# A change to a kernel

A Trainium2 kernel in raw Bass. Each change is traced through the code before it is run; then its result is given, and at the end why.

## The inputs

From the reference program:

~~~python
kernel_name = 'mk_adaln_d2_jaxref_r8_1da97c'
~~~

The reference program's inputs, by name, type and shape:

~~~text
L0_attn_x: float32 [8, 256, 128]
L0_attn_Wq: float32 [128, 128]
L0_attn_bq: float32 [128]
L0_attn_Wk: float32 [128, 128]
L0_attn_bk: float32 [128]
L0_attn_Wv: float32 [128, 128]
L0_attn_bv: float32 [128]
L0_attn_Wo: float32 [128, 128]
L0_attn_bo: float32 [128]
L0_ffn_router_w: float32 [16, 128]
L0_ffn_gate_up_proj: float32 [16, 128, 256]
L0_ffn_down_proj: float32 [16, 128, 128]
L0_ffn_shared_gate_w: float32 [512, 128]
L0_ffn_shared_up_w: float32 [512, 128]
L0_ffn_shared_down_w: float32 [128, 512]
L0_c: float32 [8, 128]
L0_wmod: float32 [128, 768]
L1_attn_W_Q: float32 [128, 128]
L1_attn_W_K: float32 [128, 128]
L1_attn_W_V: float32 [128, 128]
L1_attn_W_O: float32 [128, 128]
L1_ffn_w_gate: float32 [352, 128]
L1_ffn_w_up: float32 [352, 128]
L1_ffn_w_down: float32 [128, 352]
L1_c: float32 [8, 128]
L1_wmod: float32 [128, 768]
~~~

## The kernel

This version passes the check below. Parts that the changes do not touch are left out, as marked.

~~~python
from contextlib import ExitStack
import concourse.bass as bass
from concourse import mybir
ALU = mybir.AluOpType
ACT = mybir.ActivationFunctionType
AX_X = mybir.AxisListType.X
F32 = mybir.dt.float32
BF16 = mybir.dt.bfloat16
I32 = mybir.dt.int32
U32 = mybir.dt.uint32
ds = bass.ds
P = 128
NB, SEQ = 8, 256
TPB = SEQ // P
NT = NB * TPB
TOK = NB * SEQ
H, DH = 16, 8
HH = H // 2
# ... lines 19 to 22 left out
KNAT = 96
BLK = 32
NBLK = SEQ // BLK
# ... lines 26 to 29 left out
E, F = 16, 128
SF = 512
FT = SF // P
CAP = 32
SLOTS = CAP * P
W1 = 352
QB = 16
W1B = W1 // QB
ARENA = 25200
MAGIC = 1.5 * 2.0 ** 23
SA, CA, GA, SB, CB, GB = range(6)
def build(nc, x_in, ct_in, wmod_in, wattn0_in, bcol_in, brow_in, wattn1_in, router_in, wsh_in, wshd_in,
          wgu_in, wdn_in, ffn_up_in, ffn_down_in, out, stop=None, probe=None):
    with ExitStack() as ctx:
        def sb(name, shape, dt=F32):
            return ctx.enter_context(nc.sbuf_tensor(name, shape, dt))
        def sem(name):
            return ctx.enter_context(nc.semaphore(name))
# ... lines 48 to 50 left out
        bc = sb("bc", [P, NB, 4, P])
# ... lines 52 to 58 left out
        ident = sb("ident", [P, P])
# ... lines 60 to 68 left out
        w_gu = weights[:, 1552:1552 + 2 * E * F].rearrange("p (n f) -> p n f", n=E)
        w_dn = weights[:, 5648:5648 + E * F].rearrange("p (n e) -> p n e", n=E)
        zeros = sb("zeros", [P, 512])
        arena = sb("arena", [P, ARENA])
        class Region:
            def __init__(self):
                self.at = 0
            def take(self, n, dt=F32):
                words = n if dt in (F32, I32, U32) else (n + 1) // 2
                a = arena[:, self.at:self.at + words]
                self.at += words
                assert self.at <= ARENA, self.at
                return a if dt == F32 else a.bitcast(dt)
        ps = ctx.enter_context(nc.psum_tensor("ps", [P, 8, 512], F32))
# ... lines 83 to 88 left out
        slot_dram = nc.dram_tensor("slots", (SLOTS, P), F32).ap()
        y_dram = nc.dram_tensor("slot_results", (SLOTS, P), F32).ap()
# ... lines 91 to 114 left out
        shT = [r.take(512) for _ in range(FT)]
        sh_silu = [r.take(512) for _ in range(2)]
        et = lambda dt=F32: r.take(E * NT, dt).rearrange("p (e t) -> p e t", e=E)
        logit, is_top, tie, rank_in, total, upto, slot_of, picked = (et() for _ in range(8))
        onehot = et()
        onehotb = et(BF16)
        by_low = r.take(E)
        not_first = et()
        ones_e = r.take(E)
        tri = r.take(P, BF16)
        ones = r.take(P, BF16)
        top, low, score, pos = (r.take(NT) for _ in range(4))
        pos_i = r.take(NT, I32)
        part_tiles, tiles, end, start, start_slot = (r.take(E) for _ in range(5))
        tile_no = r.take(CAP * E).rearrange("p (i e) -> p i e", i=CAP)
        tile_no_i = r.take(CAP * E, I32).rearrange("p (i e) -> p i e", i=CAP)
# ... lines 131 to 137 stand in the diff
            return {**named, **{n + "0": start.get(n, 0) for n in named}}
        s_in = sems("in", "x ct wmod attn bias")
        s_id = sem("ident_made")
        s_half = sem("half_set")
        s_silu = sem("c_silu")
        mod = [sems(f"mod{i}", "spread col_mm col_read bc_mm bc_read done step") for i in range(2)]
        scb = h[:, 0:NB, :]
        ln = [sems("ln", "stat fold root xn xn_free bank_free")]
        for i, xn_end in ((1, NT), (2, 2 * NT + 1), (3, 3 * NT + 1)):
            ln.append(sems("ln", stat=NT * i, fold=7 * i, root=i, xn=xn_end, xn_free=(NB + 2) * ((i + 1) // 2),
                            bank_free=(NB + 2) * ((i + 1) // 2)))
        def act_mod_silu(act):
            act.wait_ge(s_in["ct"], 16)
            act.activation(sc[:], ct[:], ACT.Silu).then_inc(s_silu, 1)
        def dve_mod_spread(dve, L):
# ... lines 153 to 155 left out
            dve.tensor_copy(scb, sc[:, L, :].unsqueeze(2).to_broadcast([P, NB, P])).then_inc(m["spread"], 1)
        def pe_mod(pe, L):
# ... lines 158 to 160 left out
            for n, kind in enumerate((SA, CA)):
                mm = pe.matmul(ps_m[:, n * NB:(n + 1) * NB], wmod[:, L, kind, :], sc[:, L, :], start=True, stop=True)
            mm.then_inc(m["col_mm"], 1)
# ... lines 164 to 168 left out
        def act_mod(act, L):
            m = mod[L]
            if L:
                act.wait_ge(moe["added"], 3)
            act.wait_ge(m["col_mm"], 1)
            act.activation(modc[:, L, SA, :], ps_m[:, 0:NB], ACT.Copy).then_inc(m["col_read"], 1)
            act.activation(modc[:, L, CA, :], ps_m[:, NB:2 * NB], ACT.Copy, bias=1.0).then_inc(m["col_read"], 1)
# ... lines 176 to 191 left out
                dve.scalar_tensor_tensor(t1, g, -1.0, g, ALU.mult, ALU.max).then_inc(m["step"], 1)
                dve.tensor_scalar(t2, g, 0.0, 2.0, ALU.is_ge, ALU.mult).then_inc(m["step"], 1)
                dve.wait_ge(m["step"], n + 2)
                dve.tensor_scalar(t1, t1, 0.25, None, ALU.max).then_inc(m["step"], 1)
                dve.wait_ge(m["step"], n + 3)
                dve.scalar_tensor_tensor(g, t2, 1.0, t1, ALU.subtract, ALU.mult).then_inc(m["step"], 1)
# ... lines 198 to 242 left out
        def act_ln_modulate(act, s, L):
            act.wait_ge(mod[L]["col_read"], 2)
            act.sem_inc(s["bank_free"], 2)
            with act.Fori(0, NB // 2) as i:
                for p in range(2):
                    b = 2 * i + p
                    act.wait_ge(s["xn_free"], s["xn_free0"] + b + 3)
                    act.activation(hT[:, ds(b * SEQ, SEQ)], ps_nat[p][:, 0:SEQ], ACT.Identity,
                                   bias=modc[:, L, SA, ds(b, 1)],
                                   scale=modc[:, L, CA, ds(b, 1)]).then_inc(s["bank_free"], 1)
# ... lines 253 to 302 left out
        def pe_project_v(pe, s, L, src):
            for t in range(NT):
                if t % 4 == 0 and t >= 8:
                    pe.wait_ge(s["v_read"], s["v_read0"] + t // 4 - 1)
                mm = pe.matmul(ps_nat[t // 4 % 2][:, t % 4 * P:(t % 4 + 1) * P], src[:, t * P:(t + 1) * P],
# ... lines 308 to 320 left out
        class Att:
            def __init__(self, L):
                self.L = L
                self.slots = 8 if L == 0 else 4
                self.hs = self.slots // 2
                self.nat = 2 * self.slots
                self.keys = SEQ if L == 0 else P
                if L:
                    return
                self.s = sems("att", "qk_free qk_mm full_free part_free part0 part1 rest1 v_mm v_read "
                                  "nat_mm nat_read max_hi max_lo t_mm exp pv o_read misc_mm misc_read den "
                                  "y_added v_aug v_zero rows_zero consts")
                for n in ("stored", "stack", "rows"):
                    made["att"][n] = [[sem(f"att_{n}{i}{j}") for j in range(2)] for i in range(2)]
                self.s = sems("att", stored=(0, 0))
# ... lines 336 to 341 left out
            def plain(self, n):
                per = self.nat // 4
# ... lines 344 to 367 left out
        def pe_plain(pe, a, b, p, k, n):
# ... lines 369 to 376 left out
            for c, hd in enumerate(heads):
                k0 = 0 if a.L == 0 else qt * P
                mm = pe.matmul(ps_nat[n % 2][:, c * w:(c + 1) * w], stack_q[p][0:KNAT, hd, qt * P:(qt + 1) * P],
                               stack_k[p][0:KNAT, hd, k0:k0 + w], start=True, stop=True)
            mm.then_inc(s["nat_mm"], 1)
        def pe_scores(pe, a, b, p, k, u):
# ... lines 383 to 390 left out
            for c, (hd, kt, q0, nq) in enumerate(units):
                mm = pe.matmul(ps_t[u % 2][:, c * w:(c + 1) * w], stack_k[p][:, hd, kt * P:(kt + 1) * P],
                               stack_q[p][:, hd, q0:q0 + nq], start=True, stop=True)
            mm.then_inc(s["t_mm"], 1)
        def pe_values(pe, a, b, p, u):
# ... lines 396 to 403 left out
            for c, (hd, kt, q0, nq) in enumerate(units):
                jj, cc = divmod(hd - HH * hf, 4)
                mm = pe.matmul(ps_pv[32 * cc:32 * cc + 32, jj * SEQ + q0:jj * SEQ + q0 + nq],
# ... lines 407 to 409 left out
        def pe_max_T(pe, a, b, hf):
# ... lines 411 to 414 left out
            for qt in range(TPB):
                mm = pe.transpose(m_b[0:2 * HH, qt * P:(qt + 1) * P],
                                  mx_hl[hf][:, qt].rearrange("p a h -> p (a h)"), identb[:])
            mm.then_inc(s["misc_mm"], 1)
        def pe_o_T(pe, a, b, hf):
# ... lines 420 to 422 left out
            for qt in range(TPB):
                for jj in range(2):
                    mm = pe.transpose(ps_m[:, (2 * qt + jj) * P:(2 * qt + jj + 1) * P],
                                      o_sb[hf][:, jj * SEQ + qt * P:jj * SEQ + (qt + 1) * P], ident[:])
            mm.then_inc(s["misc_mm"], 1)
        def pe_on_T(pe, a, b):
            s = a.s
            pe.wait_ge(s["misc_read"], s["misc_read0"] + a.misc(b, "on"))
            for qt in range(TPB):
                mm = pe.transpose(ps_m[:, qt * P:(qt + 1) * P], o_nat[:, qt, :], ident[:])
            mm.then_inc(s["misc_mm"], 1)
        def pe_out(pe, a, b):
            s = a.s
            pe.wait_ge(s["misc_read"], s["misc_read0"] + a.misc(b, "wo"))
            for qt in range(TPB):
                mm = pe.matmul(ps_m[:, qt * P:(qt + 1) * P], oT[:, qt * P:(qt + 1) * P], wattn[a.L][:, 3, :],
# ... lines 439 to 482 left out
        def dve_max(dve, a, b, n):
            s = a.s
            hf, qt, heads = a.plain(n)
            per = a.nat // 4
# ... lines 487 to 692 left out
        def sp_iteration(sp, a, b, p, last=False, tail=False):
# ... lines 694 to 700 left out
        def sp_attention(sp, a):
            s = a.s
            for side in range(2):
                for turn in range(2):
                    sp.wait_ge(s["stored"][side][turn], s["stored0"][side] + (96, 160)[side])
            for b in range(2):
                for hf in range(2):
                    sp_stack(sp, a, b, b, hf)
            sp_rows(sp, a, 0, 0, 0)
            sp_iteration(sp, a, 0, 0)
            with sp.Fori(0, (NB - 4) // 2) as i:
                sp_iteration(sp, a, 2 * i + 1, 1)
                sp_iteration(sp, a, 2 * i + 2, 0)
            sp_iteration(sp, a, NB - 3, 1)
            sp_iteration(sp, a, NB - 2, 0, tail=True)
            sp_iteration(sp, a, NB - 1, 1, last=True, tail=True)
# ... lines 717 to 724 stand in the diff
                dve.tensor_scalar(h[:, ds(t, 1), :].rearrange("p a e -> p (a e)"),
                                  x[:, ds(t, 1), :].rearrange("p a e -> p (a e)"),
                                  lnt[:, 1, ds(t, 1)], lnt[:, 7, ds(t, 1)], ALU.subtract, ALU.mult).then_inc(s["xn"], 1)
            dve.wait_ge(s["xn"], s["xn0"] + NT)
            hb = h[:].rearrange("p (b t) e -> p b t e", b=NB)
            spread = lambda kind: bc[:, :, kind, :].unsqueeze(2).to_broadcast([P, NB, TPB, P])
            dve.tensor_tensor(hb, hb, spread(2), ALU.mult).then_inc(s["xn"], 1)
            dve.wait_ge(s["xn"], s["xn0"] + NT + 1)
            dve.tensor_tensor(hb, hb, spread(1), ALU.add).then_inc(ready, 1)
        def pe_h_transpose(pe):
            pe.wait_ge(moe["h_ready"], 1)
            for t in range(NT):
                if t % 4 == 0 and t >= 8:
                    pe.wait_ge(moe["hT"], t // 4 - 1)
                tr = pe.transpose(ps_nat[t // 4 % 2][:, t % 4 * P:(t % 4 + 1) * P], h[:, t, :], ident[:])
                if t % 4 == 3:
                    tr.then_inc(moe["hT_bank"], 1)
        def act_hT_out(act):
            for g in range(4):
                act.wait_ge(moe["hT_bank"], g + 1)
                act.activation(hT[:, g * 512:(g + 1) * 512], ps_nat[g % 2], ACT.Copy).then_inc(moe["hT"], 1)
        def pool_moe_constants(pool):
# ... lines 747 to 751 left out
            pool.iota(tile_no_i, pattern=[[1, CAP], [0, E]], base=0, channel_multiplier=0).then_inc(m["consts"], 1)
            pool.iota(expert[:, 0:E], pattern=[[-1, E]], base=E, channel_multiplier=0).then_inc(m["consts"], 1)
# ... lines 754 to 758 left out
            pool.tensor_copy(by_low, expert[:, 0:E]).then_inc(m["consts"], 1)
        MOE_CONSTS = 10
        def pe_router(pe):
            pe.wait_ge(moe["hT"], 4)
            pe.wait_ge(moe["weights"], 16 * 5)
            for t in range(NT):
                mm = pe.matmul(ps_nat[0][:, t * E:(t + 1) * E], hT[:, t * P:(t + 1) * P], w_router,
                               start=True, stop=True)
            mm.then_inc(moe["logit_mm"], 1)
        def dve_pick(dve):
            m, te = moe, lambda a: a.rearrange("p e t -> p t e")
            dve.wait_ge(m["logit_mm"], 1)
            dve.tensor_copy(te(logit), ps_nat[0][:, 0:NT * E].rearrange("p (t e) -> p t e", t=NT)).then_inc(m["router"], 1)
# ... lines 772 to 782 left out
            dve.tensor_tensor(onehot, weight, low.unsqueeze(1).to_broadcast([P, E, NT]), ALU.is_equal).then_inc(m["router"], 1)
            dve.wait_ge(m["router"], 6)
            dve.tensor_copy(onehotb, onehot).then_inc(m["onehot"], 1)
        def act_score(act):
            act.wait_ge(moe["router"], 2)
            act.activation(score, top, ACT.Sigmoid).then_inc(moe["score"], 1)
        def pe_count(pe):
            pe.wait_ge(moe["onehot"], 1)
            flat = onehotb.rearrange("p e t -> p (e t)")
            pe.matmul(ps_nat[1][:, 0:E * NT], tri, flat, start=True, stop=True)
            pe.matmul(ps_nat[1][:, 256:256 + E * NT], ones, flat, start=True, stop=True).then_inc(moe["count_mm"], 1)
        def dve_scale(dve):
            m = moe
            dve.wait_ge(m["score"], 1)
            dve.tensor_tensor(h_scaled, h[:], score.unsqueeze(2).to_broadcast([P, NT, P]), ALU.mult).then_inc(m["scaled"], 1)
        def dve_slots(dve):
            m = moe
            n = [6]
            def step(ins):
                n[0] += 1
                ins.then_inc(m["router"], 1)
                dve.wait_ge(m["router"], n[0])
# ... lines 805 to 811 left out
            step(dve.tensor_scalar(tiles, part_tiles, MAGIC, MAGIC, ALU.add, ALU.subtract))
            step(dve.tensor_tensor_scan(end, ones_e, tiles, 0.0, ALU.mult, ALU.add))
            step(dve.tensor_tensor(start, end, tiles, ALU.subtract))
            step(dve.tensor_scalar(start_slot, start, float(P), None, ALU.mult))
            step(dve.tensor_tensor(rank_in, v(ps_nat[1][:, 0:256]), upto, ALU.add))
            step(dve.tensor_tensor(rank_in, rank_in, total, ALU.subtract))
            step(dve.tensor_tensor(slot_of, rank_in, start_slot.unsqueeze(2).to_broadcast([P, E, NT]), ALU.add))
            step(dve.tensor_tensor(picked, slot_of, onehot, ALU.mult))
            step(dve.tensor_reduce(pos, picked.rearrange("p e t -> p t e"), AX_X, ALU.add))
            dve.tensor_copy(pos_i, pos).then_inc(m["pos"], 1)
            step(dve.tensor_tensor(past, end.unsqueeze(1).to_broadcast([P, CAP, E]), tile_no, ALU.is_le))
            step(dve.tensor_reduce(expert_f, past, AX_X, ALU.add))
            step(dve.tensor_scalar(expert_c, expert_f, E - 1.0, None, ALU.min))
            dve.tensor_copy(expert, expert_c).then_inc(m["expert"], 1)
        def pool_scatter(pool):
            m = moe
            pool.wait_ge(m["pos"], 1)
            pool.wait_ge(m["scaled"], 1)
            pool.wait_ge(m["zeroed"], 16 * 8)
            for t in range(NT):
                pool.indirect_dma_start(slot_dram, bass.IndirectOffsetOnAxis(ap=pos_i[:, t:t + 1], axis=0),
# ... lines 833 to 840 stand in the diff
        def dve_moe_add(dve):
            m = moe
            dve.wait_ge(m["sh_out"], 5)
            dve.wait_ge(m["gathered"], 16 * NT)
            n = 0
            g4 = gathered.rearrange("p (b t) e -> p b t e", b=NB)
            for out_, a, b_ in ((gathered, gathered, shared),
                                (g4, g4, bc[:, :, 3, :].unsqueeze(2).to_broadcast([P, NB, TPB, P])),
                                (x[:], x[:], gathered)):
                n += 1
                dve.tensor_tensor(out_, a, b_, ALU.mult if n == 2 else ALU.add).then_inc(m["added"], 1)
                dve.wait_ge(m["added"], n)
        def pe_shared(pe):
            m = moe
            pe.sem_inc(m["up_read"], 2)
            pe.sem_inc(m["down_mm"], 1)
            def down(c, f):
                pe.wait_ge(m["sh_act"], 4 * c + f + 1)
                if f == 0:
                    pe.wait_ge(m["sh_out"], c + 1)
                for k in range(4):
                    mm = pe.matmul(ps_pv[:, k * P:(k + 1) * P], shT[f][:, k * P:(k + 1) * P], w_shd[:, f, :],
                                   start=f == 0 and k == 0, stop=f == FT - 1, skip_group_check=True)
                mm.then_inc(m["down_mm"], 1)
            with pe.Fori(0, 4) as c:
                for f in range(FT):
                    pe.wait_ge(m["up_read"], 4 * c + f + 1)
                    for a in range(2):
                        mm = pe.matmul(ps_t[f % 2][:, a * 512:(a + 1) * 512], w_sh[:, a, f * P:(f + 1) * P],
                                       hT[:, ds(512 * c, 512)], start=True, stop=True)
                    mm.then_inc(m["up_mm"], 1)
                    if f:
                        down(c, f - 1)
                down(c, FT - 1)
        def act_shared(act):
            m = moe
            act.sem_inc(m["sh_out"], 1)
            with act.Fori(0, 4) as c:
                for f in range(FT):
                    act.wait_ge(m["up_mm"], 4 * c + f + 1)
                    act.activation(sh_silu[f % 2], ps_t[f % 2][:, 0:512], ACT.Silu).then_inc(m["sh_silu"], 1)
                act.wait_ge(m["down_mm"], 4 * c + 5)
                act.activation(shared[:, ds(4 * c, 4), :], ps_pv.rearrange("p (t e) -> p t e", t=4), ACT.Copy)                   .then_inc(m["sh_out"], 1)
        def dve_shared(dve):
            m = moe
            with dve.Fori(0, 4) as c:
                for f in range(FT):
                    dve.wait_ge(m["sh_silu"], 4 * c + f + 1)
                    dve.wait_ge(m["down_mm"], 4 * c + 1)
# ... lines 890 to 985 stand in the diff
        block_score = sb("block_score", [NBLK, NBLK])
        best8 = sb("best8", [NBLK, 8])
        best_at = sb("best_at", [NBLK, 8], U32)
        h_sel = h[:].rearrange("p t e -> p (t e)")
        def dve_block_sums(dve):
            dve.wait_ge(ln[2]["bank_free"], ln[2]["bank_free0"] + NB + 2)
            dve.tensor_reduce(sums, hT[:].rearrange("p (n k) -> p n k", k=BLK), AX_X, ALU.add).then_inc(sel["sum"], 1)
        def pe_block_qk(pe):
            pe.wait_ge(sel["sum"], 1)
            pe.wait_ge(mod[1]["col_read"], 2)
            for side in range(2):
                mm = pe.matmul(ps_m[:, side * 64:side * 64 + 64], wattn[1][:, side, :], sums, start=True, stop=True)
            mm.then_inc(sel["mm"], 1)
            pe.wait_ge(sel["read"], 1)
            for b in range(NB):
                mm = pe.matmul(ps_m[0:NBLK, 256:256 + NBLK], pooled[:, 0, b, :], pooled[:, 1, b, :],
                               start=b == 0, stop=b == NB - 1)
            mm.then_inc(sel["mm"], 1)
        def dve_select(dve):
            dve.wait_ge(sel["mm"], 1)
            dve.tensor_copy(pooled[:].rearrange("p a b n -> p (a b n)"), ps_m[:, 0:128]).then_inc(sel["read"], 1)
            dve.wait_ge(sel["mm"], 2)
            dve.tensor_copy(block_score[:], ps_m[0:NBLK, 256:256 + NBLK]).then_inc(sel["score"], 1)
            dve.wait_ge(sel["score"], 1)
            dve.max(best8[:], block_score[:]).then_inc(sel["score"], 1)
            dve.wait_ge(sel["score"], 2)
            dve.max_index(best_at[:], best8[:], block_score[:]).then_inc(sel["picked"], 1)
            dve.wait_ge(sel["picked"], 1)
            blocks = lambda a: a.rearrange("p (b i n) -> p b i n", b=NB, i=NBLK)
            for i in range(NBLK):
                best = dve.value_load(best_at[i:i + 1, 0:1], min_val=0, max_val=NBLK - 1)
# ... lines 1017 to 1023 stand in the diff
            o[0] += n
            return weights[:, o[0] - n:o[0]]
        wu_nat = wtake(6 * P).rearrange("p (t k) -> p t k", t=6)
        wd_nat = wtake(W1)
        wuT = wtake(2 * W1)
        wdT = wtake(3 * P).rearrange("p (f e) -> p f e", f=3)
# ... lines 1030 to 1044 stand in the diff
            n = src.shape[-1] // QB
            wide = lambda a: a.unsqueeze(2).to_broadcast([P, n, QB])
            k = n0
            def then(ins):
                nonlocal k
                ins.then_inc(step, 1)
                k = k + 1
                eng.wait_ge(step, k)
            then(eng.tensor_reduce(mx_, blk(src), AX_X, ALU.max, apply_absolute_value=True))
            then(eng.tensor_scalar(scale, mx_, 1.0 / 6.0, 1e-12, ALU.mult, ALU.max))
            then(eng.reciprocal(inv, scale))
            then(eng.scalar_tensor_tensor(blk(norm), blk(src), 1.0 - 2.0 ** -21, wide(inv), ALU.mult, ALU.mult))
            then(eng.tensor_scalar(magic.bitcast(I32), norm.bitcast(I32), 0x7F800000, None, ALU.bitwise_and))
            then(eng.tensor_scalar(magic, magic, 1.0, 1.5 * 2.0 ** 22, ALU.max, ALU.mult))
            then(eng.tensor_tensor(norm, norm, magic, ALU.add))
            then(eng.tensor_tensor(norm, norm, magic, ALU.subtract))
            if out_ is None:
                return None
            return eng.tensor_tensor(blk(out_), blk(norm), wide(scale), ALU.mult)
        def sp_ffn_weights(sp):
            sp.wait_ge(moe["y"], CAP)
            sp.dma_start(wu_nat[:, 0:5, :], ffn_up_in[0:5 * P, :].rearrange("(t p) k -> p t k", p=P)).then_inc(ffn["loaded"], 16)
            sp.dma_start(wu_nat[:, 5, :], ffn_up_in[2 * W1 - P:2 * W1, :]).then_inc(ffn["loaded"], 16)
            sp.dma_start(wd_nat, ffn_down_in).then_inc(ffn["loaded"], 16)
        def dve_ffn_weights(dve):
            f = ffn
            dve.wait_ge(moe["y"], CAP)
            dve.wait_ge(f["loaded"], 48)
            wu = wu_nat.rearrange("p t k -> p (t k)")
            fp4(dve, f["q_step"], 0, wu, wu, q_norm, q_magic, q_max, q_scale, q_inv).then_inc(f["wq"], 1)
            dve.wait_ge(f["wq"], 1)
            fp4(dve, f["q_step"], Q_STEPS, wd_nat, wd_nat, q_norm[:, 0:W1], q_magic[:, 0:W1], q_max[:, 0:W1B],
                q_scale[:, 0:W1B], q_inv[:, 0:W1B]).then_inc(f["wq"], 1)
        def pe_ffn_weights(pe):
            f = ffn
            pe.wait_ge(f["wq"], 2)
            pe.wait_ge(att[1].s["v_read"], att[1].s["v_read0"] + NT // 4)
            for t in range(6):
                mm = pe.transpose(ps_nat[t // 4][:, t % 4 * P:(t % 4 + 1) * P], wu_nat[:, t, :], ident[:])
            mm.then_inc(f["wT_mm"], 1)
            for t in range(3):
                w = min(P, W1 - t * P)
                mm = pe.transpose(ps_m[0:w, t * P:(t + 1) * P], wd_nat[:, t * P:t * P + w], ident[:])
            mm.then_inc(f["wT_mm"], 1)
        def act_ffn_weights(act):
            f = ffn
            act.wait_ge(f["wT_mm"], 1)
            act.activation(wuT[:, 0:512], ps_nat[0], ACT.Copy).then_inc(f["wT"], 1)
            act.activation(wuT[:, 512:576], ps_nat[1][:, 0:64], ACT.Copy).then_inc(f["wT"], 1)
            act.activation(wuT[:, 576:704], ps_nat[1][:, P:2 * P], ACT.Copy).then_inc(f["wT"], 1)
# ... lines 1095 to 1190 stand in the diff
        def _(sp):
            sp.dma_start(x[:], x_in.rearrange("(t p) e -> p t e", p=P)).then_inc(s_in["x"], 16)
            sp.dma_start(ct[:], ct_in).then_inc(s_in["ct"], 16)
            sp.dma_start(wmod[:], wmod_in).then_inc(s_in["wmod"], 16)
            sp.dma_start(wattn[0][:], wattn0_in).then_inc(s_in["attn"], 16)
            sp.dma_start(bcol[:], bcol_in).then_inc(s_in["bias"], 16)
            sp.dma_start(brow[:], brow_in.unsqueeze(0).to_broadcast([P, 2, P])).then_inc(s_in["bias"], 16)
            for dst, src in ((w_router, router_in), (w_sh, wsh_in), (w_shd, wshd_in), (w_gu, wgu_in), (w_dn, wdn_in)):
                sp.dma_start(dst, src).then_inc(moe["weights"], 16)
            sp.wait_ge(moe["zero"], 1)
            for q in range(8):
                sp.dma_start(slot_dram[q * 512:(q + 1) * 512, :].rearrange("(p a) e -> p (a e)", p=P), zeros[:])\
                    .then_inc(moe["zeroed"], 16)
# ... lines 1204 to 1214 left out
            if stop == "att1":
                sp.wait_ge(att[1].s["y_added"], att[1].s["y_added0"] + NB + 1)
                sp.dma_start(out.rearrange("(t p) e -> p t e", p=P), x[:]).then_inc(s_out, 16)
                sp.wait_ge(s_out, 16)
        @block.gpsimd
        def _(pool):
            pool.memset(half[:], -0.5).then_inc(s_half, 1)
            pool.memset(zeros[:], 0.0).then_inc(moe["zero"], 1)
            pool.memset(ident[:], 0.0).then_inc(s_id, 1)
# ... lines 1224 to 1231 left out
            pool.wait_ge(mod[0]["step"], 8)
            pool.wait_ge(s_in["bias"], 32)
            pool.wait_ge(ln[0]["xn"], NT)
            pool.tensor_tensor(h[:, 0:NB, :], bc[:, :, 0, :], brow[:, 1, :].unsqueeze(1).to_broadcast([P, NB, P]),
                               op=ALU.mult).then_inc(s_bo, 1)
# ... lines 1237 to 1254 left out
        def _(act):
# ... lines 1256 to 1272 left out
        def _(dve):
# ... lines 1274 to 1308 left out
        def _(pe):
# ... lines 1310 to 1359 left out
def kernel(**inputs):
# ... lines 1361 to 1369 left out
    result = run_bass_kernel_spmd(nc, [arrays], core_ids=[0])
    return result.results[0]["out"].reshape(NB, SEQ, P)
~~~

## The check

Each version is built for the chip and then run in the instruction-level simulator with its race detector on. The run must end, and the outputs must be finite and agree with the reference within bounds. A version can fail by a data race, a semaphore race, a deadlock, NaN or inf, wrong values, a read of memory that it has not written, or a refusal by the build. The simulator fills memory that was never written with NaN and refuses most reads of bytes that still belong to an earlier tile.

## Change 1, to the kernel above

~~~diff
--- before.py
+++ after.py
@@ -131,7 +131,8 @@
         past = r.take(CAP * E).rearrange("p (i e) -> p i e", i=CAP)
         expert_f, expert_c = r.take(CAP), r.take(CAP)
         expert = r.take(CAP, I32)
-        slot_in, slot_T, ex_silu, ex_act, ex_T, ex_y = ([r.take(P) for _ in range(2)] for _ in range(6))
+        slot_in, ex_y = ([r.take(P) for _ in range(4)] for _ in range(2))
+        slot_T, ex_silu, ex_act, ex_T = ([r.take(P) for _ in range(2)] for _ in range(4))
         made = {}
         def sems(prefix, names="", **start):
             named = made.setdefault(prefix, {n: sem(f"{prefix}_{n}") for n in names.split()})
@@ -717,8 +718,8 @@
         moe = sems("moe", "zero zeroed weights consts h_ready hT_bank hT logit_mm router onehot count_mm "
                    "pos expert score scaled scattered gathered up_mm up_read sh_silu sh_act down_mm sh_out "
                    "tA_mm slot_T gu_mm silu act tB_mm ex_T y_mm y added")
-        moe["slot_in"] = [sem(f"moe_slot_in{p}") for p in range(2)]
-        moe["y_stored"] = [sem(f"moe_y_stored{p}") for p in range(2)]
+        moe["slot_in"] = [sem(f"moe_slot_in{p}") for p in range(4)]
+        moe["y_stored"] = [sem(f"moe_y_stored{p}") for p in range(4)]
         def dve_ln_token_major(dve, s, ready):
             dve.wait_ge(s["root"], s["root0"] + 1)
             with dve.Fori(0, NT) as t:
@@ -833,8 +834,8 @@
                                         h_scaled[:, t, :], None).then_inc(m["scattered"], 16)
         def pool_gather(pool):
             m = moe
-            for p in range(2):
-                pool.wait_ge(m["y_stored"][p], 16 * CAP // 2)
+            for p in range(XBUF):
+                pool.wait_ge(m["y_stored"][p], 16 * CAP // XBUF)
             for t in range(NT):
                 pool.indirect_dma_start(gathered[:, t, :], None, y_dram,
                                         bass.IndirectOffsetOnAxis(ap=pos_i[:, t:t + 1], axis=0)).then_inc(m["gathered"], 16)
@@ -890,96 +891,113 @@
                     dve.tensor_tensor(shT[f], sh_silu[f % 2], ps_t[f % 2][:, 512:1024], ALU.mult).then_inc(m["sh_act"], 1)
                     dve.wait_ge(m["sh_act"], 4 * c + f + 1)
                     dve.sem_inc(m["up_read"], 1)
-        def staged(eng, stages, tiles=CAP):
-            depth = len(stages)
-            def step(i, p, k):
-                for d, stage in enumerate(stages):
-                    if stage is None or (isinstance(i, int) and not 0 <= i - d < tiles):
-                        continue
-                    stage(i - d, (p + d) % 2, k - (1 if d > p else 0) - (1 if d > p + 2 else 0))
-            for i in range(6):
-                step(i, i % 2, i // 2)
-            with eng.Fori(3, tiles // 2) as j:
-                step(2 * j, 0, j)
-                step(2 * j + 1, 1, j)
-            for i in range(tiles, tiles + depth - 1):
-                step(i, i % 2, i // 2)
-        def later(i):
-            return not isinstance(i, int) or i >= 2
+        class Item:
+            def __init__(self, j, unroll, at):
+                self.j, self.unroll, self.at = j, unroll, at
+                self.i = unroll * j + at
+            def buf(self, n):
+                return self.at % n
+            def turn(self, n):
+                return self.unroll // n * self.j + self.at // n
+            def reuses(self, n):
+                return not isinstance(self.i, int) or self.i >= n
+        def staged(eng, stages, items, unroll, head):
+            depth = max(d for d, _ in stages)
+            def step(j, c):
+                for d, stage in stages:
+                    item = Item(j, unroll, c - d)
+                    if not isinstance(item.i, int) or 0 <= item.i < items:
+                        stage(item)
+            for j in range(head):
+                for c in range(unroll):
+                    step(j, c)
+            with eng.Fori(head, items // unroll) as j:
+                for c in range(unroll):
+                    step(j, c)
+            for i in range(items, items + depth):
+                step(i // unroll, i % unroll)
         A_BANK = [ps[:, 0, 0:P], ps[:, 1, 0:P]]
         G_BANK = [ps[:, 2, 0:2 * F], ps[:, 3, 0:2 * F]]
         B_BANK = [ps[:, 4, 0:P], ps[:, 5, 0:P]]
         Y_BANK = [ps[:, 6, 0:P], ps[:, 7, 0:P]]
+        XBUF = 4
         def sp_experts(sp):
             m = moe
-            def load(i, p, k):
-                if later(i):
-                    sp.wait_ge(m["tA_mm"], i - 1)
-                sp.dma_start(slot_in[p], slot_dram[ds(i * P, P), :]).then_inc(m["slot_in"][p], 16)
-            def store(i, p, k):
-                sp.wait_ge(m["y"], i + 1)
-                sp.dma_start(y_dram[ds(i * P, P), :], ex_y[p]).then_inc(m["y_stored"][p], 16)
+            def load(t):
+                if t.reuses(XBUF):
+                    sp.wait_ge(m["tA_mm"], t.i - XBUF + 1)
+                sp.dma_start(slot_in[t.buf(XBUF)], slot_dram[ds(t.i * P, P), :]).then_inc(m["slot_in"][t.buf(XBUF)], 16)
+            def store(t):
+                sp.wait_ge(m["y"], t.i + 1)
+                sp.dma_start(y_dram[ds(t.i * P, P), :], ex_y[t.buf(XBUF)]).then_inc(m["y_stored"][t.buf(XBUF)], 16)
             sp.wait_ge(m["scattered"], 16 * NT)
-            staged(sp, [load, None, None, None, store])
+            staged(sp, [(0, load), (6, store)], CAP, 4, 3)
         def pe_experts(pe):
             m = moe
-            def expert_of(i):
-                return pe.value_load(expert[0:1, ds(i, 1)], min_val=0, max_val=E - 1)
-            def t_in(i, p, k):
-                pe.wait_ge(m["slot_in"][p], 16 * (k + 1))
-                if later(i):
-                    pe.wait_ge(m["slot_T"], i - 1)
-                pe.transpose(A_BANK[p], slot_in[p], ident[:]).then_inc(m["tA_mm"], 1)
-            def gate_up(i, p, k):
-                pe.wait_ge(m["slot_T"], i + 1)
-                if later(i):
-                    pe.wait_ge(m["act"], i - 1)
-                pe.matmul(G_BANK[p], slot_T[p], w_gu[:, ds(expert_of(i), 1), :].rearrange("p n f -> p (n f)"),
+            def expert_of(t):
+                return pe.value_load(expert[0:1, ds(t.i, 1)], min_val=0, max_val=E - 1)
+            def t_in(t):
+                p = t.buf(2)
+                pe.wait_ge(m["slot_in"][t.buf(XBUF)], 16 * (t.turn(XBUF) + 1))
+                if t.reuses(2):
+                    pe.wait_ge(m["slot_T"], t.i - 1)
+                pe.transpose(A_BANK[p], slot_in[t.buf(XBUF)], ident[:]).then_inc(m["tA_mm"], 1)
+            def gate_up(t):
+                p = t.buf(2)
+                e = expert_of(t)
+                pe.wait_ge(m["slot_T"], t.i + 1)
+                if t.reuses(2):
+                    pe.wait_ge(m["act"], t.i - 1)
+                pe.matmul(G_BANK[p], slot_T[p], w_gu[:, ds(e, 1), :].rearrange("p n f -> p (n f)"),
                           start=True, stop=True).then_inc(m["gu_mm"], 1)
-            def t_act(i, p, k):
-                pe.wait_ge(m["act"], i + 1)
-                if later(i):
-                    pe.wait_ge(m["ex_T"], i - 1)
+            def t_act(t):
+                p = t.buf(2)
+                pe.wait_ge(m["act"], t.i + 1)
+                if t.reuses(2):
+                    pe.wait_ge(m["ex_T"], t.i - 1)
                 pe.transpose(B_BANK[p], ex_act[p], ident[:]).then_inc(m["tB_mm"], 1)
-            def down(i, p, k):
-                pe.wait_ge(m["ex_T"], i + 1)
-                if later(i):
-                    pe.wait_ge(m["y"], i - 1)
-                pe.matmul(Y_BANK[p], ex_T[p], w_dn[:, ds(expert_of(i), 1), :].rearrange("p n f -> p (n f)"),
+            def down(t):
+                p = t.buf(2)
+                e = expert_of(t)
+                pe.wait_ge(m["ex_T"], t.i + 1)
+                if t.reuses(2):
+                    pe.wait_ge(m["y"], t.i - 1)
+                pe.matmul(Y_BANK[p], ex_T[p], w_dn[:, ds(e, 1), :].rearrange("p n f -> p (n f)"),
                           start=True, stop=True).then_inc(m["y_mm"], 1)
             pe.wait_ge(m["expert"], 1)
             pe.wait_ge(m["sh_out"], 5)
             pe.wait_ge(m["up_read"], 18)
-            staged(pe, [t_in, gate_up, t_act, down])
+            staged(pe, [(0, t_in), (1, gate_up), (3, t_act), (4, down)], CAP, 4, 3)
         def act_experts(act):
             m = moe
-            def silu(i, p, k):
-                act.wait_ge(m["gu_mm"], i + 1)
-                act.activation(ex_silu[p], G_BANK[p][:, 0:F], ACT.Silu).then_inc(m["silu"], 1)
-            def act_T(i, p, k):
-                act.wait_ge(m["tB_mm"], i + 1)
-                if later(i):
-                    act.wait_ge(m["y_mm"], i - 1)
-                act.activation(ex_T[p], B_BANK[p], ACT.Copy).then_inc(m["ex_T"], 1)
-            staged(act, [None, silu, act_T])
+            def silu(t):
+                act.wait_ge(m["gu_mm"], t.i + 1)
+                act.activation(ex_silu[t.buf(2)], G_BANK[t.buf(2)][:, 0:F], ACT.Silu).then_inc(m["silu"], 1)
+            def act_T(t):
+                act.wait_ge(m["tB_mm"], t.i + 1)
+                if t.reuses(2):
+                    act.wait_ge(m["y_mm"], t.i - 1)
+                act.activation(ex_T[t.buf(2)], B_BANK[t.buf(2)], ACT.Copy).then_inc(m["ex_T"], 1)
+            staged(act, [(1, silu), (3, act_T)], CAP, 4, 3)
         def dve_experts(dve):
             m = moe
-            def slot(i, p, k):
-                dve.wait_ge(m["tA_mm"], i + 1)
-                if later(i):
-                    dve.wait_ge(m["gu_mm"], i - 1)
-                dve.tensor_copy(slot_T[p], A_BANK[p]).then_inc(m["slot_T"], 1)
-            def gated(i, p, k):
-                dve.wait_ge(m["silu"], i + 1)
-                if later(i):
-                    dve.wait_ge(m["tB_mm"], i - 1)
+            def slot(t):
+                dve.wait_ge(m["tA_mm"], t.i + 1)
+                if t.reuses(2):
+                    dve.wait_ge(m["gu_mm"], t.i - 1)
+                dve.tensor_copy(slot_T[t.buf(2)], A_BANK[t.buf(2)]).then_inc(m["slot_T"], 1)
+            def gated(t):
+                p = t.buf(2)
+                dve.wait_ge(m["silu"], t.i + 1)
+                if t.reuses(2):
+                    dve.wait_ge(m["tB_mm"], t.i - 1)
                 dve.tensor_tensor(ex_act[p], ex_silu[p], G_BANK[p][:, F:2 * F], ALU.mult).then_inc(m["act"], 1)
-            def result(i, p, k):
-                dve.wait_ge(m["y_mm"], i + 1)
-                if later(i):
-                    dve.wait_ge(m["y_stored"][p], 16 * k)
-                dve.tensor_copy(ex_y[p], Y_BANK[p]).then_inc(m["y"], 1)
-            staged(dve, [slot, gated, None, result])
+            def result(t):
+                dve.wait_ge(m["y_mm"], t.i + 1)
+                if t.reuses(XBUF):
+                    dve.wait_ge(m["y_stored"][t.buf(XBUF)], 16 * t.turn(XBUF))
+                dve.tensor_copy(ex_y[t.buf(XBUF)], Y_BANK[t.buf(2)]).then_inc(m["y"], 1)
+            staged(dve, [(0, slot), (2, gated), (5, result)], CAP, 4, 3)
         sel = sems("sel", "sum mm read score picked copied wfree")
         sums = stats[:].rearrange("p t s -> p (t s)")[:, 0:NB * NBLK]
         pooled = sb("pooled", [P, 2, NB, NBLK])
@@ -1017,7 +1035,7 @@
                 dve.tensor_copy(blocks(h_sel)[:, :, i, :],
                                 blocks(hT[:])[:, :, ds(best, 1), :].rearrange("p b i n -> p b (i n)"))\
                    .then_inc(sel["copied"], 1)
-        ffn = sems("ffn", "loaded q_step wq wT_mm wT h_ready hn hq tA_mm xT gu_mm silu act aq tB_mm aT down y added")
+        ffn = sems("ffn", "loaded h_norm a_norm q_step wq wT_mm wT h_ready hn hq tA_mm xT gu_mm silu act aq tB_mm aT down y added")
         s_out = sem("out_stored")
         o = [0]
         def wtake(n):
@@ -1030,15 +1048,13 @@
         q_norm, q_magic = wtake(6 * P), wtake(6 * P)
         q_max, q_scale, q_inv = (wtake(6 * P // QB) for _ in range(3))
         r = Region()
-        hn = r.take(TOK)
-        hm = r.take(TOK)
-        h_max, h_scale, h_inv = (r.take(TOK // QB) for _ in range(3))
-        hq = [r.take(P) for _ in range(2)]
-        xT = [r.take(P) for _ in range(2)]
-        f_silu, f_act, f_q, f_norm, f_magic = ([r.take(W1) for _ in range(2)] for _ in range(5))
-        f_max, f_scale, f_inv = ([r.take(W1B) for _ in range(2)] for _ in range(3))
-        aT = [r.take(3 * P).rearrange("p (f t) -> p f t", f=3) for _ in range(2)]
-        f_y = [r.take(P) for _ in range(2)]
+        PW, PP = 2 * W1, 2 * P
+        h_norm, h_magic, hq, xT = ([r.take(PP) for _ in range(2)] for _ in range(4))
+        h_max, h_scale, h_inv = ([r.take(PP // QB) for _ in range(2)] for _ in range(3))
+        f_silu, f_act, f_q, f_norm, f_magic = ([r.take(PW) for _ in range(2)] for _ in range(5))
+        f_max, f_scale, f_inv = ([r.take(PW // QB) for _ in range(2)] for _ in range(3))
+        aT = [r.take(6 * P).rearrange("p (t f n) -> p t f n", t=2, f=3) for _ in range(2)]
+        f_y = [r.take(PP) for _ in range(2)]
         Q_STEPS = 8
         def fp4(eng, step, n0, src, out_, norm, magic, mx_, scale, inv):
             blk = lambda a: a.rearrange("p (n k) -> p n k", k=QB)
@@ -1095,96 +1111,126 @@
             act.wait_ge(f["wT_mm"], 2)
             act.activation(wdT[:, 0:2, :], ps_m[:, 0:2 * P].rearrange("p (f e) -> p f e", f=2), ACT.Copy).then_inc(f["wT"], 1)
             act.activation(wdT[0:W1 - 2 * P, 2, :], ps_m[0:W1 - 2 * P, 2 * P:3 * P], ACT.Copy).then_inc(f["wT"], 1)
-        FA = [ps[:, 0, 0:P], ps[:, 1, 0:P]]
-        FG = [ps[:, 2, 0:W1], ps[:, 3, 0:W1]]
-        FU = [ps[:, 4, 0:W1], ps[:, 5, 0:W1]]
-        FB, FY = ps[:, 6, :], ps[:, 7, 0:P]
+        NPAIR = NT // 2
+        FA, FY = ps[:, 0, 0:PP], ps[:, 1, 0:PP]
+        FGU = ps[:, 2:6, :].rearrange("p (t a) n -> p t a n", t=2)
+        FB = ps[:, 6:8, :]
+        def pairs(a):
+            return a.rearrange("p (t n) -> p t n", t=2)
         def pe_ffn(pe):
             f = ffn
-            def t_in(i, p, k):
-                pe.wait_ge(f["hq"], i + 1)
-                if later(i):
-                    pe.wait_ge(f["xT"], i - 1)
-                pe.transpose(FA[p], hq[p], ident[:]).then_inc(f["tA_mm"], 1)
-            def gate_up(i, p, k):
-                pe.wait_ge(f["xT"], i + 1)
-                if later(i):
-                    pe.wait_ge(f["act"], i - 1)
-                pe.matmul(FG[p], xT[p], wuT[:, 0:W1], start=True, stop=True)
-                pe.matmul(FU[p], xT[p], wuT[:, W1:2 * W1], start=True, stop=True).then_inc(f["gu_mm"], 1)
-            def t_act(i, p, k):
-                pe.wait_ge(f["aq"], i + 1)
-                pe.wait_ge(f["aT"], 2 * i)
-                for c in range(3):
-                    w = min(P, W1 - c * P)
-                    mm = pe.transpose(FB[0:w, c * P:(c + 1) * P], f_q[p][:, c * P:c * P + w], ident[:])
+            def t_in(t):
+                p = t.buf(2)
+                pe.wait_ge(f["hq"], t.i + 1)
+                pe.wait_ge(f["xT"], t.i)
+                for n in range(2):
+                    mm = pe.transpose(FA[:, n * P:(n + 1) * P], hq[p][:, n * P:(n + 1) * P], ident[:])
+                mm.then_inc(f["tA_mm"], 1)
+            def gate_up(t):
+                p = t.buf(2)
+                pe.wait_ge(f["xT"], t.i + 1)
+                pe.wait_ge(f["act"], t.i)
+                for n in range(2):
+                    for a in range(2):
+                        mm = pe.matmul(FGU[:, n, a, 0:W1], xT[p][:, n * P:(n + 1) * P], wuT[:, a * W1:(a + 1) * W1],
+                                       start=True, stop=True)
+                mm.then_inc(f["gu_mm"], 1)
+            def t_act(t):
+                pe.wait_ge(f["aq"], t.i + 1)
+                pe.wait_ge(f["aT"], 2 * t.i)
+                for n in range(2):
+                    for c in range(3):
+                        w = min(P, W1 - c * P)
+                        mm = pe.transpose(FB[0:w, n, c * P:(c + 1) * P],
+                                          f_q[t.buf(2)][:, n * W1 + c * P:n * W1 + c * P + w], ident[:])
                 mm.then_inc(f["tB_mm"], 1)
-            def down(i, p, k):
-                pe.wait_ge(f["aT"], 2 * i + 2)
-                pe.wait_ge(f["y"], i)
-                for c in range(3):
-                    w = min(P, W1 - c * P)
-                    mm = pe.matmul(FY, aT[p][0:w, c, :], wdT[0:w, c, :], start=c == 0, stop=c == 2)
+            def down(t):
+                pe.wait_ge(f["aT"], 2 * t.i + 2)
+                pe.wait_ge(f["y"], t.i)
+                for n in range(2):
+                    for c in range(3):
+                        w = min(P, W1 - c * P)
+                        mm = pe.matmul(FY[:, n * P:(n + 1) * P], aT[t.buf(2)][0:w, n, c, :], wdT[0:w, c, :],
+                                       start=c == 0, stop=c == 2)
                 mm.then_inc(f["down"], 1)
             pe.wait_ge(f["wT"], 5)
-            staged(pe, [t_in, gate_up, t_act, down], NT)
+            staged(pe, [(1, t_in), (2, t_act), (1, gate_up), (2, down)], NPAIR, 2, 2)
         def act_ffn(act):
             f = ffn
-            def x_T(i, p, k):
-                act.wait_ge(f["tA_mm"], i + 1)
-                if later(i):
-                    act.wait_ge(f["gu_mm"], i - 1)
-                act.activation(xT[p], FA[p], ACT.Copy).then_inc(f["xT"], 1)
-            def silu(i, p, k):
-                act.wait_ge(f["gu_mm"], i + 1)
-                if later(i):
-                    act.wait_ge(f["act"], i - 1)
-                act.activation(f_silu[p], FG[p], ACT.Silu).then_inc(f["silu"], 1)
-            def a_T(i, p, k):
-                act.wait_ge(f["tB_mm"], i + 1)
-                if later(i):
-                    act.wait_ge(f["down"], i - 1)
-                act.activation(aT[p][:, 0:2, :], FB[:, 0:2 * P].rearrange("p (f t) -> p f t", f=2), ACT.Copy).then_inc(f["aT"], 1)
-                act.activation(aT[p][0:W1 - 2 * P, 2, :], FB[0:W1 - 2 * P, 2 * P:3 * P], ACT.Copy).then_inc(f["aT"], 1)
-            staged(act, [x_T, silu, a_T], NT)
+            def x_T(t):
+                act.wait_ge(f["tA_mm"], t.i + 1)
+                if t.reuses(2):
+                    act.wait_ge(f["gu_mm"], t.i - 1)
+                act.activation(xT[t.buf(2)], FA, ACT.Copy).then_inc(f["xT"], 1)
+            def silu(t):
+                act.wait_ge(f["gu_mm"], t.i + 1)
+                if t.reuses(2):
+                    act.wait_ge(f["act"], t.i - 1)
+                act.activation(pairs(f_silu[t.buf(2)]), FGU[:, :, 0, 0:W1], ACT.Silu).then_inc(f["silu"], 1)
+            def a_T(t):
+                act.wait_ge(f["tB_mm"], t.i + 1)
+                if t.reuses(2):
+                    act.wait_ge(f["down"], t.i - 1)
+                act.activation(aT[t.buf(2)][:, :, 0:2, :], FB[:, :, 0:2 * P].rearrange("p t (f n) -> p t f n", f=2),
+                               ACT.Copy).then_inc(f["aT"], 1)
+                rest_ = W1 - 2 * P
+                act.activation(aT[t.buf(2)][0:rest_, :, 2, :], FB[0:rest_, :, 2 * P:3 * P], ACT.Copy).then_inc(f["aT"], 1)
+            staged(act, [(1, x_T), (2, a_T), (1, silu)], NPAIR, 2, 2)
         def dve_ffn(dve):
             f = ffn
             dve.wait_ge(f["h_ready"], 1)
-            fp4(dve, f["q_step"], 2 * Q_STEPS, h[:].rearrange("p t e -> p (t e)"), None, hn, hm, h_max, h_scale, h_inv)
-            def q_out(i, p, k):
-                if later(i):
-                    dve.wait_ge(f["tA_mm"], i - 1)
-                per = P // QB
-                dve.tensor_tensor(hq[p].rearrange("p (n k) -> p n k", k=QB),
-                                  hn[:, ds(i * P, P)].rearrange("p (n k) -> p n k", k=QB),
-                                  h_scale[:, ds(i * per, per)].unsqueeze(2).to_broadcast([P, per, QB]),
-                                  ALU.mult).then_inc(f["hq"], 1)
-            def act_q(i, p, k):
-                dve.wait_ge(f["silu"], i + 1)
-                dve.tensor_tensor(f_act[p], f_silu[p], FU[p], ALU.mult).then_inc(f["act"], 1)
-                dve.wait_ge(f["act"], i + 1)
-                if later(i):
-                    dve.wait_ge(f["tB_mm"], i - 1)
-                fp4(dve, f["q_step"], 3 * Q_STEPS + Q_STEPS * i, f_act[p], f_q[p], f_norm[p], f_magic[p], f_max[p],
-                    f_scale[p], f_inv[p]).then_inc(f["aq"], 1)
-            def gated(i, p, k):
-                dve.wait_ge(f["down"], i + 1)
-                if later(i):
-                    dve.wait_ge(f["added"], i - 1)
-                dve.tensor_tensor(f_y[p], FY, bc[:, ds(k, 1), 3, :].rearrange("p a e -> p (a e)"), ALU.mult).then_inc(f["y"], 1)
-            staged(dve, [q_out, act_q, None, gated], NT)
+            def h_q(t):
+                p = t.buf(2)
+                if t.reuses(2):
+                    dve.wait_ge(f["hq"], t.i - 1)
+                fp4(dve, f["q_step"], 2 * Q_STEPS + 2 * Q_STEPS * t.i, h[:].rearrange("p t e -> p (t e)")[:, ds(t.i * PP, PP)],
+                    None, h_norm[p], h_magic[p], h_max[p], h_scale[p], h_inv[p])
+                dve.sem_inc(f["h_norm"], 1)
+            def act_q(t):
+                p = t.buf(2)
+                dve.wait_ge(f["silu"], t.i + 1)
+                dve.tensor_tensor(pairs(f_act[p]), pairs(f_silu[p]), FGU[:, :, 1, 0:W1], ALU.mult).then_inc(f["act"], 1)
+                dve.wait_ge(f["act"], t.i + 1)
+                if t.reuses(2):
+                    dve.wait_ge(f["aq"], t.i - 1)
+                fp4(dve, f["q_step"], 3 * Q_STEPS + 2 * Q_STEPS * t.i, f_act[p], None, f_norm[p], f_magic[p], f_max[p],
+                    f_scale[p], f_inv[p])
+                dve.sem_inc(f["a_norm"], 1)
+            def gated(t):
+                dve.wait_ge(f["down"], t.i + 1)
+                if t.reuses(2):
+                    dve.wait_ge(f["added"], t.i - 1)
+                dve.tensor_tensor(pairs(f_y[t.buf(2)]), pairs(FY), bc[:, ds(t.i, 1), 3, :].to_broadcast([P, 2, P]),
+                                  ALU.mult).then_inc(f["y"], 1)
+            staged(dve, [(0, h_q), (1, act_q), (2, gated)], NPAIR, 2, 2)
         def pool_ffn(pool):
             f = ffn
-            def add(i, p, k):
-                pool.wait_ge(f["y"], i + 1)
-                xt = x[:, ds(i, 1), :].rearrange("p a e -> p (a e)")
-                pool.tensor_tensor(xt, xt, f_y[p], op=ALU.add).then_inc(f["added"], 1)
-            staged(pool, [add], NT)
+            def scaled(out_, norm, scale):
+                blk = lambda a: a.rearrange("p (n k) -> p n k", k=QB)
+                n = norm.shape[-1] // QB
+                return pool.tensor_tensor(blk(out_), blk(norm), scale.unsqueeze(2).to_broadcast([P, n, QB]), op=ALU.mult)
+            def h_out(t):
+                p = t.buf(2)
+                pool.wait_ge(f["h_norm"], t.i + 1)
+                if t.reuses(2):
+                    pool.wait_ge(f["tA_mm"], t.i - 1)
+                scaled(hq[p], h_norm[p], h_scale[p]).then_inc(f["hq"], 1)
+            def a_out(t):
+                p = t.buf(2)
+                pool.wait_ge(f["a_norm"], t.i + 1)
+                if t.reuses(2):
+                    pool.wait_ge(f["tB_mm"], t.i - 1)
+                scaled(f_q[p], f_norm[p], f_scale[p]).then_inc(f["aq"], 1)
+            def add(t):
+                pool.wait_ge(f["y"], t.i + 1)
+                xt = x[:, ds(2 * t.i, 2), :]
+                pool.tensor_tensor(xt, xt, pairs(f_y[t.buf(2)]), op=ALU.add).then_inc(f["added"], 1)
+            staged(pool, [(0, h_out), (1, a_out), (2, add)], NPAIR, 2, 2)
         def sp_out(sp):
-            with sp.Fori(0, NT) as t:
+            with sp.Fori(0, NPAIR) as t:
                 sp.wait_ge(ffn["added"], t + 1)
-                sp.dma_start(out[ds(t * P, P), :], x[:, ds(t, 1), :].rearrange("p a e -> p (a e)")).then_inc(s_out, 16)
-            sp.wait_ge(s_out, 16 * NT)
+                sp.dma_start(out[ds(t * PP, PP), :].rearrange("(t p) e -> p t e", p=P), x[:, ds(2 * t, 2), :]).then_inc(s_out, 16)
+            sp.wait_ge(s_out, 16 * NPAIR)
         s_bo = sem("out_bias")
         block = ctx.enter_context(nc.Block())
         @block.sync
~~~

### Trace

1. Diff hunks, in order.
 - `slot_in, ex_y`: two buffers to four. `slot_T, ex_silu, ex_act, ex_T` keep two.
 - `slot_in` and `y_stored` become four semaphores each.
 - `pool_gather` waits on `XBUF` semaphores.
 - `later` is dropped and `staged` rewritten around `Item`, with explicit depths, unroll and head.
 - Expert stages are re-timed: sp 0/6, pe 0/1/3/4, act 1/3, dve 0/2/5.
 - `h_norm` and `a_norm` semaphores are added to `ffn`.
 - The FFN arena layout works on token pairs, with `hn`/`hm` replaced by double buffers.
 - FFN banks: `FA` 0, `FY` 1, `FGU` 2 to 5, `FB` 6 and 7.
 - `dve_ffn` quantises h per pair inside the pipeline. Pool does the final scale multiplies. `sp_out` stores pairs.

2. `staged` with (CAP, 4, 3). Head steps are 0 to 11, `Fori(3, 8)` covers 12 to 31, and the tail starts at 32. In the loop the smallest item is 12 - 6 = 6, so treating a symbolic item as reusing a buffer of 4 is right. For step 13, d = 6: at = 1 - 6 = -5, i = 12 - 5 = 7, `buf(4)` = -5 % 4 = 3 = 7 % 4, `turn(4)` = 3 + (-2) = 1 = 7 // 4. Negative offsets work. The tail on SP runs steps 32 to 37, and the last store is item 31. Complete.

3. Does the expert schedule lock? At step s PE runs t_in(s), gate_up(s-1), t_act(s-3), down(s-4). gate_up(s-1) needs slot(s-1) from DVE step s-1 and `act` >= s-2, which gated(s-3) of DVE step s-1 gives. gated(s-2) needs silu(s-2) from ACT step s-1. down(s-4) needs act_T(s-4) from ACT step s-1 and result(s-6) from DVE step s-1. result(s-5) needs down(s-5) of PE step s-1 and store(s-9) of SP step s-3. Within one step, slot(s) follows t_in(s) and act_T(s-3) follows t_act(s-3), both one way only. Every other edge points back a step, so no cycle exists.

4. Four-deep DMA buffers. load(4) waits `tA_mm` >= 1, so t_in(0) has read `slot_in[0]`. PE waits 16 * (turn + 1) on a semaphore of that slot, and load(i+4) cannot be issued before t_in(i) finished, so partial increments of two DMAs never mix. The Trainium skill's DMA page asks for one semaphore per in-flight slot; that is met. result(4) waits `y_stored[0]` >= 16, the full count of store(0). Middle trip: result(13) waits `y_stored[1]` >= 48, the stores of items 1, 5 and 9. `pool_gather` waits 16 * 32 // 4 = 128 on each, the eight stores per slot.

5. Banks in the expert phase: gate_up(i) waits `act` >= i - 1, so gated(i-2), and through it silu(i-2), are done with `G_BANK[p]`. t_in waits `slot_T` >= i - 1, t_act waits `ex_T` >= i - 1, down waits `y` >= i - 1. Each closes its bank. `value_load` moved ahead of the data waits but stays behind `pe.wait_ge(m["expert"], 1)`. Its printed calls on PE rise from 16 to 32; how the builder hands out registers is not shown.

6. Space. The expert region grows by 4 * 128 = 512 words; part of its total lies in omitted lines 91 to 114 and cannot be formed. The FFN region: 8 * 256 = 2048, 6 * 16 = 96, 10 * 704 = 7040, 6 * 44 = 264, 2 * 768 = 1536, 2 * 256 = 512, in all 11496 words of 25200. It fits.

7. FFN semaphore arithmetic for `q_step`. `fp4` starts with `k = n0`. Each `then` increments `step` by 1, sets k = k + 1 and waits for `step` >= k. There are eight `then` calls: max, scale, reciprocal, norm, mask, magic, add, subtract. The final multiply does not touch `step`. The weight calls use n0 = 0 and n0 = `Q_STEPS` = 8, so the semaphore stands at 16 when `dve_ffn` begins.

8. Who starts where? h_q uses `2 * Q_STEPS + 2 * Q_STEPS * t.i` = 16 + 16i. act_q uses `3 * Q_STEPS + 2 * Q_STEPS * t.i` = 24 + 16i. Those numbers suit the order h_q(0), act_q(0), h_q(1), act_q(1). The real order comes from `staged(dve, [(0, h_q), (1, act_q), (2, gated)], NPAIR, 2, 2)`.
 - Step 0 (j=0, c=0): h_q(0), n0 = 16, semaphore 16 to 24. act_q(-1) is skipped.
 - Step 1 (j=0, c=1): h_q(1) comes first, since `for d, stage in stages` keeps list order. Its n0 = 32, while the semaphore is 24.
 
9. Following h_q(1): `t.reuses(2)` is false for i = 1, so there is no leading wait. `tensor_reduce` raises `q_step` to 25, k becomes 33, and DVE executes a wait for 33. Could another engine supply the missing eight? Every printed `fp4` call has DVE as engine; Pool's `scaled` increments only `hq` and `aq`; `dve.sem_inc` touches `h_norm` and `a_norm`. The eight increments belong to act_q(0), which sits behind h_q(1) in the same DVE stream. The wait can never be met.

10. Would a middle trip agree? With true starts, act_q(0) would begin at 32 against n0 = 24, and h_q(2) at 40 against n0 = 48. The h_q numbers are always 8 too high for i >= 1 and the act_q numbers 8 too low until the last. The mismatch is systematic, not an edge effect.

11. What else happens before the stall? Pool runs h_out(0): `h_norm` is 1, raised after the last q_step wait of h_q(0), so the inputs have landed. PE transposes to bank 0, ACT copies `xT[0]`, PE writes banks 2 to 5, and ACT writes `f_silu[0]`. That chain is ordered through `hq`, `tA_mm`, `xT` and `gu_mm`. ACT and PE then stop for want of `act` and `aq`, which DVE never gives. SP waits in `sp_out` for `added` >= 1.

12. Remaining FFN places: `bc[:, ds(t.i, 1), 3, :]` takes batch i for pair i, right since `TPB` is 2. Pool operands `f_norm`, `f_scale`, `x` and `f_y` are all in SBUF, as the Trainium skill's GPSIMD page requires. `FY` columns 0 to 255 form two accumulation groups issued one after the other in one bank; the second start clears bits, not data, and the first group is already closed.

13. Weighing: the expert rewrite holds, and space and register use show no visible fault. The `q_step` offset is certain on every schedule and stops DVE at the second h pair. The forecast is a hang: DVE waits on `q_step` >= 33 with the value at 25, and all other engines wait behind it.

Verdict before the run: it deadlocks (chance of passing: 2 in 100).

### Result

The version deadlocked.

~~~text
DeadlockException: Deadlock detected!
simulate(): machine quiescent with 18 timeline(s) still parked — deadlock:
  core 0 I-1298: parked on SemWait { wait: SyncWait { sync_type: semaphore, id: 214, ant_name: Some("ffn_h_norm"), wait_mode: sem_ge_imm, wait_value: Some(2), wait_reg: None }, receive_overhead_ns: 35 }
  core 0 I-2171: parked on SemWait { wait: SyncWait { sync_type: semaphore, id: 223, ant_name: Some("ffn_tA_mm"), wait_mode: sem_ge_imm, wait_value: Some(2), wait_reg: None }, receive_overhead_ns: 8 }
  core 0 I-3968: parked on SemWait { wait: SyncWait { sync_type: semaphore, id: 216, ant_name: Some("ffn_q_step"), wait_mode: sem_ge_imm, wait_value: Some(33), wait_reg: None }, receive_overhead_ns: 7 }
[cut]
~~~

## Trying a fix

Steps 8 and 9 found this. `ffn_q_step` at 33 is the first `fp4` wait of `h_q(1)`; `ffn_h_norm` at 2 is Pool's `h_out(1)` and `ffn_tA_mm` at 2 is ACT's `x_T(1)`, both behind it. Running `act_q` before `h_q` matches both offsets.

~~~diff
--- before.py
+++ after.py
@@ -1203,5 +1203,5 @@
                 dve.tensor_tensor(pairs(f_y[t.buf(2)]), pairs(FY), bc[:, ds(t.i, 1), 3, :].to_broadcast([P, 2, P]),
                                   ALU.mult).then_inc(f["y"], 1)
-            staged(dve, [(0, h_q), (1, act_q), (2, gated)], NPAIR, 2, 2)
+            staged(dve, [(1, act_q), (0, h_q), (2, gated)], NPAIR, 2, 2)
         def pool_ffn(pool):
             f = ffn
~~~

DVE now runs h_q(0), act_q(0), h_q(1), act_q(1), with starts 16, 24, 32, 40, up to act_q(7) at 136, as the formulas say. act_q(s-1) needs only pair s-1, whose `h_norm` was given a step earlier, so no cycle appears. No semaphore or space is added. The risk left is a race or rounding fault in the pair pipeline that the hang hid. Chance of passing: 88 in 100.

The patched version passed the check.

The pass confirms that DVE gets past h_q(1) and that the pair pipeline behind it holds in the simulator; the patched version was not run on a chip. The patch cures the fault but gives up an overlap: h_q(s) now stands behind act_q(s-1) and its `silu` wait. The start values could be mended instead, to 8 + 16i for h_q and 32 + 16i for act_q, with h_q(0) kept at 16 and act_q(7) at 136. The forecast's "needs only pair s-1" is false: `dve.wait_ge(f["aq"], t.i - 1)` also asks for pair s-3.

## Why change 1 failed

A wait for an absolute count can be met only if the counted increments do not stand behind it in the same stream. Here `fp4` in h_q(1) waits for 33 with the count at 25, the eight missing increments are act_q(0)'s, behind it on DVE, and no printed instruction of another engine raises `q_step`. Before the change, h was quantised once ahead of `staged`, so act_q alone counted inside the pipeline, from `3 * Q_STEPS`. The failing program on a chip would wait for ever at that point (not run).

The trace in hindsight. Steps 7 to 9 decided it, and the run bore them out.

Step 11 is false in "ACT and PE then stop for want of `act` and `aq`". PE issues t_in(1) next, which waits for `hq` >= 2, and ACT issues x_T(1), which waits for `tA_mm` >= 2, as printed.

Step 3 is false in "Every other edge points back a step". load(s) to t_in(s) and gate_up(s-1) to silu(s-1) also lie within one step. Both run one way, so no cycle follows.

Step 6 left the expert region's total open, and step 5 the register use. The failing version was built and ran to the FFN, and the patched version passed, so neither was a fault.

To carry over. When a stage whose helper waits on absolute counts of a shared semaphore is moved into a software pipeline, write out the real issue order of the first two steps and compare each call's start value with the semaphore. Two stages that share the count need start values that match their order in head, steady state and tail, or a semaphore each.
